# A change to a kernel

A Trainium2 kernel in raw Bass. Each change is traced through the code before it is run; then its result is given, and at the end why.

## The inputs

From the reference program:

~~~python
kernel_name = 'mk_conv_seq_d1_conv_nchw1024_r2_447b41'
_drawn_inputs = setup_inputs
def setup_inputs(seed: int=0):
    np.random.seed(seed)
    _w = jnp.asarray
    def _rec_inputs():
        import jax
        import jax.numpy as jnp
        _gk = jax.random.key(seed)
        x = -4.65e-05 + 0.9999 * jax.random.normal(jax.random.fold_in(_gk, 1), (8, 512, 32, 48), jnp.float32)
        return x
    x = _rec_inputs()
    def _L0_conv_setup():
        import jax, jax.numpy as jnp
        import numpy as np
        EPS = 1e-12
        key = jax.random.key(seed)
        k1, k2, k3, k4 = jax.random.split(key, 4)
        B, C, H, W_sp = (8, 512, 32, 48)
        N = 40
        x = jax.random.normal(k1, (B, C, H, W_sp), dtype=jnp.float32)
        centroids = jax.random.normal(k2, (N, C), dtype=jnp.float32)
        W = jax.random.normal(k3, (C, C), dtype=jnp.float32) * 0.02
        b = jax.random.normal(k4, (C,), dtype=jnp.float32) * 0.02
        return {'x': x, 'centroids': centroids, 'W': W, 'b': b}
    _L0_conv_all = _L0_conv_setup()
    _L0_conv_in = {k: v for k, v in _L0_conv_all.items() if k in ('centroids', 'W', 'b')}
    del _L0_conv_all
    return {'x': x, 'L0_conv_centroids': _L0_conv_in['centroids'], 'L0_conv_W': _L0_conv_in['W'], 'L0_conv_b': _L0_conv_in['b']}
def setup_inputs(seed=0):
    import zlib
    import numpy as np
    out = dict(_drawn_inputs(seed))
    spreads = {}
    factors = {}
    for name, (base, spread) in spreads.items():
        noise = np.random.default_rng([zlib.crc32(name.encode()), seed]).standard_normal(out[name].shape)
        drawn = base * np.exp(spread * noise) if base else spread * noise
        out[name] = jnp.asarray(drawn.astype(out[name].dtype))
    for name, factor in factors.items():
        out[name] = (out[name] * factor).astype(out[name].dtype)
    return out
~~~

## The kernel

This version passes the check below. Lines that stand in the diff are not repeated here, as marked.

~~~python
from contextlib import ExitStack
import numpy as np
import concourse.bass as bass
from concourse import mybir
F32 = mybir.dt.float32
F32R = mybir.dt.float32r
BF16 = mybir.dt.bfloat16
ALU = mybir.AluOpType
ACT = mybir.ActivationFunctionType
AXIS_X = mybir.AxisListType.X
P = 128
BATCH, C, HW, N = 8, 512, 32 * 48, 40
KC = C // P
UNIT = 512
PARTS = HW // UNIT
UNITS = BATCH * PARTS
TILES = UNIT // P
Q = 4
QT = UNIT // Q
BLK = 32
NPAD = 64
HALF = TILES // 2
COPIES = 3
NK = COPIES * N
LAG = 2
EPS = 1e-12
class Step:
    def __init__(self, i, base):
        self.i, self.base = i, base
    def plus(self, n):
        return Step(self.i, self.base + n)
    def times(self, per, plus):
        fixed = per * self.base + plus
        return fixed if self.i is None else self.i * (2 * per) + fixed
def wait(eng, sem, value):
    if isinstance(value, int) and value <= 0:
        return
    eng.wait_ge(sem, value)
def build(nc, x, cent, w, bias, out):
    ctx = ExitStack()
    with ctx:
        def sb(name, shape, dt):
            return ctx.enter_context(nc.sbuf_tensor(name, shape, dt))
        def sem(name):
            return ctx.enter_context(nc.semaphore(name))
        X = [sb(f"x{j}", [P, KC, HW], F32) for j in range(2)]
        XS = [sb(f"xs{j}", [P, C // BLK, QT], F32) for j in range(2)]
# ... lines 48 to 87 stand in the diff
        main = [ctx.enter_context(nc.psum_tensor(f"main{j}", [P, UNIT], F32)) for j in range(2)]
        gat = ctx.enter_context(nc.psum_tensor("gat", [P, 2, UNIT], F32))
        fa = ctx.enter_context(nc.psum_tensor("fa", [P, 2, UNIT], F32))
        fb = ctx.enter_context(nc.psum_tensor("fb", [P, 2, UNIT], F32))
        simP = [fa[:, 0, 0:256], fa[:, 1, 0:256], fa[:, 0, 256:512]]
        simT = fb[:, :, :].rearrange("p a (s h n) -> p (a s h) n", h=2, n=NPAD)
        ohP = fa[:, :, :].rearrange("p a n -> p (a n)").bitcast(BF16)
        sumP, copP = fb[:, 0, :], fb[0:NK, 1, :]
        x_in = [[sem(f"x_in{j}_{u}") for u in range(PARTS)] for j in range(2)]
# ... lines 97 to 102 stand in the diff
        wT_ps, wh_done, wl_done = sem("wt_ps"), sem("wh_done"), sem("wl_done")
# ... lines 104 to 114 stand in the diff
        x_blocks = x.rearrange("b (m j) s -> b j m s", j=BLK)
        out_rows = out.rearrange("b (k p) s -> b p k s", p=P)
        block = ctx.enter_context(nc.Block())
        def wT(k):
            return (main[0][:, :], main[1][:, :], gat[:, 0, :], gat[:, 1, :])[k]
        def par(b, p=0):
            return (b.base + p) % 2
        def conv_unit(b, p):
            d, q = divmod(p - LAG, PARTS)
            bm = b.plus(d)
            return bm, q, bm.i is not None or 0 <= bm.base < BATCH
        def images(eng, body, lo=1, hi=BATCH - 1):
            for n in range(lo):
                body(Step(None, n))
            pairs = (hi - lo) // 2
            with eng.Fori(0, pairs) as i:
                body(Step(i, lo))
                body(Step(i, lo + 1))
            for n in range(lo + 2 * pairs, BATCH):
                body(Step(None, n))
        def index(b):
            return slice(b.base, b.base + 1) if b.i is None else bass.ds(b.times(1, 0), 1)
# ... lines 137 to 143 stand in the diff
            def load_xs(b, u):
                wait(sp, tr_done, b.times(PARTS, u - 1))
                for q in range(Q):
                    at = u * UNIT + q * QT
                    sp.dma_start(XS[par(b, u)][q * BLK:(q + 1) * BLK, :, :],
                                 x_blocks[index(b), :, :, at:at + QT].rearrange("b j m s -> (b j) m s")
                                 ).then_inc(xs_in[par(b, u)], 16)
            def store(b, p):
                bm, u, there = conv_unit(b, p)
                if not there:
                    return
                wait(sp, relu_done, b.times(KC * PARTS, KC * (p - LAG + 1)))
                sp.dma_start(out_rows[index(bm), :, :, u * UNIT:(u + 1) * UNIT].rearrange("b p k s -> (b p) k s"),
                             OUT[par(b, p - LAG)][:, :, :]).then_inc(out_done[par(b, p - LAG)], 16)
            def body(b):
                n1, n2 = b.plus(1), b.plus(2)
                has1 = b.i is not None or n1.base < BATCH
                has2 = b.i is not None or n2.base < BATCH
                store(b.plus(-1), PARTS - 1)
                if has1:
                    load_x(n1, 2)
                    load_xs(n1, 2)
                if has2:
                    load_xs(n2, 0)
                store(b, 0)
                if has2:
                    load_x(n2, 0)
                    load_xs(n2, 1)
                store(b, 1)
                if has2:
# ... lines 174 to 188 stand in the diff
            load_xs(second, 0)
            load_xs(second, 1)
            images(sp, body, 1, BATCH - 2)
            end = Step(None, BATCH)
            store(end.plus(-1), PARTS - 1)
            store(end, 0)
            store(end, 1)
            for j in range(2):
                sp.wait_ge(out_done[j], 16 * (UNITS // 2))
# ... lines 198 to 234 stand in the diff
        def _(dve):
            v_ = nc.vector
            def transpose_unit(b, u):
                wait(dve, xs_in[par(b, u)], unit_loads(b, u))
                wait(dve, c_done, b.times(1, 0))
                v_.transpose(XT[:, u, :, :].rearrange("p t (m j) -> p m t j", j=BLK),
                             XS[par(b, u)][:, :, :]).then_inc(tr_done, 1)
            def unit_loads(b, u):
                fixed = 16 * Q * ((PARTS * b.base + u) // 2 + 1)
                return fixed if b.i is None else b.i * (16 * Q * PARTS) + fixed
            def argmax(b):
                shape = [P, PARTS * TILES, N]
                sims = simT[:, 0:PARTS * TILES, 0:N]
                steps = 4
                wait(dve, simT_done, b.times(1, 1))
                wait(dve, oh_done, b.times(1, 0))
                v_.tensor_reduce(best[:, :], sims, AXIS_X, ALU.max).then_inc(arg_step, 1)
                wait(dve, arg_step, b.times(steps, 1))
                v_.tensor_tensor(tie[:, :, :], sims, best[:, :].unsqueeze(2).to_broadcast(shape),
                                 ALU.is_ge).then_inc(arg_step, 1)
                wait(dve, arg_step, b.times(steps, 2))
                v_.tensor_tensor(rank[:, :, :], tie[:, :, :], weight[:, :].unsqueeze(1).to_broadcast(shape),
                                 ALU.mult).then_inc(arg_step, 1)
                wait(dve, arg_step, b.times(steps, 3))
                v_.tensor_reduce(first[:, :], rank[:, :, :], AXIS_X, ALU.max).then_inc(arg_step, 1)
                wait(dve, arg_step, b.times(steps, 4))
                wait(dve, c_done, b.times(1, 0))
                wait(dve, oh3_done, b.times(1, 0))
                v_.tensor_tensor(oh[:, :, 0:N], rank[:, :, :], first[:, :].unsqueeze(2).to_broadcast(shape),
                                 ALU.is_equal).then_inc(oh_done, 1)
            def averages(b):
                steps = 6
                wait(dve, ohT_done, b.times(1, 1))
                wait(dve, g_ready, b.times(1, 0))
                v_.tensor_scalar(count1[:, :], count[:, :], 1.0, None, ALU.max).then_inc(avg_step, 1)
                wait(dve, avg_step, b.times(steps, 1))
                v_.reciprocal(rcount[:, :], count1[:, :]).then_inc(avg_step, 1)
                wait(dve, avg_step, b.times(steps, 2))
# ... lines 273 to 287 stand in the diff
                wait(dve, hi_done, b.times(PARTS, p - 1))
                wait(dve, lo_done, b.times(PARTS, p - 1))
                k = slice(2 * half, 2 * half + 2)
                v_.tensor_tensor(Z[par(b, p)][:, k, :], gat[:, :, :], X[par(b)][:, k, p * UNIT:(p + 1) * UNIT],
                                 ALU.subtract).then_inc(z_done, 1)
            def scale_delta(b, p):
                z = Z[par(b, p)]
# ... lines 295 to 300 stand in the diff
                j = par(b, p)
                v_.tensor_tensor(YL[j][:, :, :], Z[j][:, :, :], YH[j][:, :, :].bitcast(F32),
                                 ALU.subtract).then_inc(lo_done, 1)
            def body(b):
                nxt = b.plus(1)
                there = b.i is not None or nxt.base < BATCH
                for p in range(PARTS):
                    before, q = (b, p - 1) if p else (b.plus(-1), PARTS - 1)
                    delta(b, p, 0)
                    if there and p == 0:
                        transpose_unit(nxt, 0)
                    if there and p == 1:
                        transpose_unit(nxt, 2)
                    delta(b, p, 1)
                    if there and p == 0:
# ... lines 316 to 324 stand in the diff
            for n in range(N):
                last = v_.memset(weight[:, n:n + 1], float(NPAD - n))
            last.then_inc(const_done, 1)
            v_.memset(cnorm, 0.0).then_inc(craw_done, 1)
            dve.wait_ge(cstat_done, 2)
            s = lambda c: cstat[0:N, c:c + 1]
            v_.tensor_scalar(s(2), s(1), EPS, None, ALU.max).then_inc(cstat_done, 1)
            dve.wait_ge(cstat_done, 3)
            v_.reciprocal(s(3), s(2)).then_inc(cstat_done, 1)
            dve.wait_ge(cstat_done, 4)
            v_.scalar_tensor_tensor(out=s(4), in0=s(0), scalar=s(3), in1=s(2),
                                    op0=ALU.mult, op1=ALU.add).then_inc(cstat_done, 1)
            dve.wait_ge(cstat_done, 5)
            v_.tensor_scalar(s(5), s(4), 0.5, EPS, ALU.mult, ALU.max).then_inc(cstat_done, 1)
            dve.wait_ge(cstat_done, 6)
            v_.reciprocal(s(6), s(5)).then_inc(cstat_done, 1)
            dve.wait_ge(cstat_done, 7)
# ... lines 342 to 354 stand in the diff
        @block.scalar
        def _(act):
# ... lines 357 to 363 stand in the diff
                wait(act, one_done, b.times(PARTS, p + 1))
# ... lines 365 to 373 stand in the diff
                j = par(b, p - LAG)
                wait(act, main_done, b.times(KC * PARTS, KC * (p - LAG) + o + 1))
                if o == 0:
                    fixed = 16 * ((PARTS * b.base + p - LAG) // 2)
                    wait(act, out_done[j], fixed if b.i is None else b.i * (16 * PARTS) + fixed)
                a_.activation(OUT[j][:, o, :], main[o % 2][:, :], ACT.Relu, bias=bcol[:, o:o + 1]
                              ).then_inc(relu_done, 1)
# ... lines 381 to 386 stand in the diff
            def copy_onehot(b):
                wait(act, oh_done, b.times(1, 1))
                wait(act, ohP_done, b.times(1, 0))
                a_.activation(oh3[:, :, :, :], oh[:, :, 0:N].unsqueeze(2).to_broadcast(
                    [P, PARTS * TILES, COPIES, N]), ACT.Copy).then_inc(oh3_done, 1)
            def evacuate_onehot(b):
                wait(act, ohP_done, b.times(1, 1))
                wait(act, g_ready, b.times(1, 0))
                wait(act, gat_done, b.times(KC * PARTS, -KC * PARTS))
                a_.activation(ohT[par(b)][:, :], ohP[0:NK, 0:HW], ACT.Copy, accum_out=count[:, :]
                              ).then_inc(ohT_done, 1)
# ... lines 398 to 404 stand in the diff
                for p in range(PARTS):
                    before, q = (b, p - 1) if p else (b.plus(-1), PARTS - 1)
                    if before.i is not None or before.base >= 0:
                        relu(before, q, 3)
# ... lines 409 to 423 stand in the diff
                        copy_sums(nxt)
                    relu(b, p, 2)
                    exp(b, p)
                    if there and p == 1:
                        copy_onehot(nxt)
            act.wait_ge(c_in, 16)
            a_.activation(csq[0:N, :], craw[0:N, :], ACT.Square, accum_out=cstat[0:N, 0:1]).then_inc(cstat_done, 1)
            act.wait_ge(cstat_done, 1)
            a_.activation(cstat[0:N, 1:2], cstat[0:N, 0:1], ACT.Sqrt).then_inc(cstat_done, 1)
# ... lines 433 to 448 stand in the diff
            relu(end, 0, 0)
            high(end.plus(-1), PARTS - 1)
            for o in (1, 2, 3):
                relu(end, 0, o)
            for o in range(KC):
                relu(end, 1, o)
        @block.tensor
        def _(pe):
            t_ = nc.tensor
            def similarities(b, u):
                loaded = 16 * (b.base // 2 + 1)
                wait(pe, x_in[par(b)][u], loaded if b.i is None else b.i * 16 + loaded)
                wait(pe, ohT_done, b.times(1, 0))
                if u == 2:
                    wait(pe, simS_done, b.times(PARTS, 1))
                rows = X[par(b)]
                for k in range(KC):
                    for h in range(2):
                        toks = rows[:, k, u * UNIT:(u + 1) * UNIT].rearrange("p (q s) -> p q s", q=Q)
                        last = t_.matmul(simP[u][NPAD * h:NPAD * (h + 1), :], cnT[:, k, :],
                                         toks[:, :, h * HALF * BLK:(h + 1) * HALF * BLK],
                                         start=(k == 0), stop=(k == KC - 1))
                last.then_inc(a_done, 1)
            def transpose_sims(b):
                wait(pe, simS_done, b.times(PARTS, PARTS))
                wait(pe, g_ready, b.times(1, 0))
                for u in range(PARTS):
                    for t in range(HALF):
                        s = u * HALF + t
                        last = t_.transpose(fb[:, s // 4, (s % 4) * P:(s % 4 + 1) * P], simS[:, u, t, :], ident[:, :])
                last.then_inc(simT_done, 1)
            def slot(u, t):
                return (u * HALF + t % HALF) * 2 + t // HALF
            def transpose_onehot(b):
                wait(pe, oh3_done, b.times(1, 1))
                wait(pe, simS_done, b.times(PARTS, PARTS))
                for u in range(PARTS):
                    for t in range(TILES):
                        dst = ohP[0:NK, u * UNIT:(u + 1) * UNIT].rearrange("n (q t i) -> n q t i", q=Q, t=TILES)
                        last = t_.transpose(dst[:, :, t, :], oh3[:, slot(u, t), :, :].rearrange("p r n -> p (r n)"),
                                            identb[:, :])
                last.then_inc(ohP_done, 1)
            def sum_clusters(b, units):
                if units[0] == 0:
                    wait(pe, oh_done, b.times(1, 1))
                wait(pe, tr_done, b.times(PARTS, units[-1] + 1))
                for u in units:
                    for t in range(HALF):
                        for h in range(2):
                            tile = HALF * h + t
                            last = t_.matmul(sumP[NPAD * h:NPAD * (h + 1), :], oh[:, slot(u, tile), :],
                                             XT[:, u, tile, :], start=(u == 0 and t == 0),
                                             stop=(u == PARTS - 1 and t == HALF - 1))
# ... lines 502 to 510 stand in the diff
                if half == 0:
                    wait(pe, exp_done, b.times(PARTS, p))
                    wait(pe, z_done, b.times(2 * PARTS, 2 * p))
                else:
                    wait(pe, z_done, b.times(2 * PARTS, 2 * p + 1))
                for j in range(2):
                    k = 2 * half + j
                    t_.matmul(gat[:, j, :], G[:, k * P:(k + 1) * P], ohT[par(b)][:, p * UNIT:(p + 1) * UNIT],
# ... lines 519 to 526 stand in the diff
                j = par(b, p - LAG)
                if o == 0:
                    wait(pe, hi_done, b.times(PARTS, p - LAG + 1))
                    wait(pe, lo_done, b.times(PARTS, p - LAG + 1))
                wait(pe, relu_done, b.times(KC * PARTS, KC * (p - LAG) + o - 1))
                cols = slice(o * P, (o + 1) * P)
                for k in range(KC):
                    t_.matmul(main[o % 2][:, :], WH[:, k, cols], YH[j][:, k, :], start=(k == 0), stop=False)
                    t_.matmul(main[o % 2][:, :], WH[:, k, cols], YL[j][:, k, :], start=False, stop=False)
                    last = t_.matmul(main[o % 2][:, :], WL[:, k, cols], YH[j][:, k, :], start=False,
                                     stop=(k == KC - 1))
                last.then_inc(main_done, 1)
            def body(b):
# ... lines 540 to 546 stand in the diff
                        similarities(nxt, 2)
                    if there and p == 2:
# ... lines 549 to 555 stand in the diff
                        sum_clusters(nxt, [1, 2])
                    convolve(b, p, 1)
                    if there and p == 1:
                        transpose_sims(nxt)
                    convolve(b, p, 2)
                    if there and p == 2:
                        add_halves(nxt)
                    sum_squares(b, p)
                    convolve(b, p, 3)
            pe.wait_ge(const_done, 7)
            pe.wait_ge(ident_done, 6)
            pe.wait_ge(cn_done, 1)
            for k in range(KC):
# ... lines 569 to 579 stand in the diff
                similarities(b0, u)
# ... lines 581 to 586 stand in the diff
            end = Step(None, BATCH)
            for p in range(LAG):
                for o in range(KC):
                    convolve(end, p, o)
def kernel(x, L0_conv_centroids, L0_conv_W, L0_conv_b):
    import concourse.bacc as bacc
    from concourse.bass_utils import run_bass_kernel_spmd
    nc = bacc.Bacc("TRN2", target_bir_lowering=False, num_devices=1)
    x = np.asarray(x)
    shape = x.shape
    arrays = {
        "x": np.ascontiguousarray(x).reshape(BATCH, C, HW),
        "centroids": np.ascontiguousarray(L0_conv_centroids),
        "w": np.ascontiguousarray(L0_conv_W),
        "bias": np.ascontiguousarray(L0_conv_b),
    }
    args = [nc.dram_tensor(n, a.shape, F32, kind="ExternalInput").ap() for n, a in arrays.items()]
    out = nc.dram_tensor("out", (BATCH, C, HW), F32, kind="ExternalOutput").ap()
    build(nc, *args, out)
    got = run_bass_kernel_spmd(nc, [arrays], core_ids=[0])
    return got.results[0]["out"].reshape(shape)
~~~

## The check

Each version is built for the chip and then run in the instruction-level simulator with its race detector on. The run must end, and the outputs must be finite and agree with the reference within bounds. A version can fail by a data race, a semaphore race, a deadlock, NaN or inf, wrong values, a read of memory that it has not written, or a refusal by the build. The simulator fills memory that was never written with NaN and refuses most reads of bytes that still belong to an earlier tile.

## Change 1, to the kernel above

~~~diff
--- before.py
+++ after.py
@@ -48,40 +48,46 @@
         XT = sb("xt", [P, PARTS, TILES, C], F32)
         Z = [sb(f"z{j}", [P, KC, UNIT], F32) for j in range(2)]
         SQ = sb("sq", [P, KC, UNIT], F32)
+        SH = sb("sh", [P, UNIT], F32R)
+        SL = sb("sl", [P, UNIT], F32R)
         YH = [sb(f"yh{j}", [P, KC, UNIT], F32R) for j in range(2)]
         YL = [sb(f"yl{j}", [P, KC, UNIT], F32R) for j in range(2)]
         WH = sb("wh", [P, KC, C], F32R)
         WL = sb("wl", [P, KC, C], F32R)
         OUT = [sb(f"o{j}", [P, KC, UNIT], F32) for j in range(2)]
         alpha = sb("alpha", [P, UNIT], F32)
-        simS = sb("sim_s", [P, PARTS, HALF, P], F32)
+        work = sb("work", [P, 2, C], F32)
+        simS = work[:, :, :].rearrange("p a c -> p (a c)")[:, 0:PARTS * HALF * P].rearrange(
+            "p (u t s) -> p u t s", u=PARTS, t=HALF)
+        avg, rest = work[0:NK, 0, :], work[0:NK, 1, :]
         oh = sb("oh", [P, PARTS * TILES, NPAD], F32)
         oh3 = sb("oh3", [P, PARTS * TILES, COPIES, N], BF16)
         ohT = [sb(f"oht{j}", [NK, HW], BF16) for j in range(2)]
-        sums = sb("sums", [P, C], F32)
-        avg = sb("avg", [NK, C], F32)
-        rest = sb("rest", [NK, C], F32)
-        part1 = sb("part1", [NK, C], BF16)
-        part2 = sb("part2", [NK, C], BF16)
+        sumsH = sb("sums_h", [P, C], F32R)
+        sumsL = sb("sums_l", [P, C], F32R)
+        tie_part = sb("tie_part", [P, C], BF16)
+        part = tie_part[0:NK, :]
+        tie = tie_part[:, 0:PARTS * TILES * N].rearrange("p (t n) -> p t n", n=N)
         G = sb("g", [NK, C], BF16)
         count = sb("count", [NK, 1], F32)
         count1 = sb("count1", [NK, 1], F32)
         rcount = sb("rcount", [NK, 1], F32)
         best = sb("best", [P, PARTS * TILES], F32)
-        tie = sb("tie", [P, PARTS * TILES, N], BF16)
         rank = sb("rank", [P, PARTS * TILES, N], BF16)
         first = sb("first", [P, PARTS * TILES], BF16)
         cnT = sb("cn_t", [P, KC, NPAD], F32)
+        warm = sb("warm", [P, 1], F32)
         bcol = sb("bcol", [P, KC], F32)
         ident = sb("ident", [P, P], F32)
         identb = sb("identb", [P, P], BF16)
-        ones = sb("ones", [P, P], F32)
-        select = sb("select", [P, COPIES, N], F32)
+        ones = sb("ones", [P, P], F32R)
+        select = sb("select", [P, COPIES, N], F32R)
         weight = sb("weight", [P, N], BF16)
         below2 = sb("below2", [NK, 1], F32)
         below3 = sb("below3", [NK, 1], F32)
         cstat = sb("cstat", [NPAD, 8], F32)
         Wraw = OUT[0]
+        select0 = OUT[1][:, 0, 0:NK].rearrange("p (r n) -> p r n", r=COPIES)
         craw = SQ[0:NPAD, 0, :]
         cnorm = SQ[0:NPAD, 1, :]
         csq = SQ[0:NPAD, 2, :]
@@ -97,6 +103,7 @@
         xs_in = [sem(f"xs_in{j}") for j in range(2)]
         w_in, c_in, b_in = sem("w_in"), sem("c_in"), sem("b_in")
         out_done = [sem(f"out_done{j}") for j in range(2)]
+        warm_done = sem("warm_done")
         const_done, ident_done = sem("const_done"), sem("ident_done")
         craw_done, cstat_done, cn_done, cnT_ps, cnT_done = (
             sem("craw_done"), sem("cstat_done"), sem("cn_done"), sem("cnt_ps"), sem("cnt_done"))
@@ -104,11 +111,14 @@
         a_done, simS_done, simT_done = sem("a_done"), sem("sims_done"), sem("simt_done")
         arg_step, oh_done, oh3_done = sem("arg_step"), sem("oh_done"), sem("oh3_done")
         ohP_done, ohT_done = sem("ohp_done"), sem("oht_done")
-        tr_done, c_done, sums_done, cop_done = sem("tr_done"), sem("c_done"), sem("sums_done"), sem("cop_done")
+        tr_done, c_done, cop_done = sem("tr_done"), sem("c_done"), sem("cop_done")
+        sumsH_done, sumsL_done = sem("sumsh_done"), sem("sumsl_done")
         avg_step, g_ready = sem("avg_step"), sem("g_ready")
-        gat_done, z_done, sq_done, add_step, s_done = (
-            sem("gat_done"), sem("z_done"), sem("sq_done"), sem("add_step"), sem("s_done"))
-        one_done, exp_done, za_done, y_done = sem("one_done"), sem("exp_done"), sem("za_done"), sem("y_done")
+        gat_done, z_done, sq_done = sem("gat_done"), sem("z_done"), sem("sq_done")
+        add01_done, add23_done, s_done, sh_done, sl_done = (
+            sem("add01_done"), sem("add23_done"), sem("s_done"), sem("sh_done"), sem("sl_done"))
+        y01_done, y23_done = sem("y01_done"), sem("y23_done")
+        one_done, exp_done, za_done = sem("one_done"), sem("exp_done"), sem("za_done")
         hi_done, lo_done, main_done, relu_done = (
             sem("hi_done"), sem("lo_done"), sem("main_done"), sem("relu_done"))
         x_rows = x.rearrange("b (k p) s -> b p k s", p=P)
@@ -137,7 +147,8 @@
         @block.sync
         def _(sp):
             def load_x(b, u):
-                wait(sp, y_done, b.times(PARTS, u + 1 - 2 * PARTS))
+                wait(sp, y01_done, b.times(PARTS, u + 1 - 2 * PARTS))
+                wait(sp, y23_done, b.times(PARTS, u + 1 - 2 * PARTS))
                 sp.dma_start(X[par(b)][:, :, u * UNIT:(u + 1) * UNIT],
                              x_rows[index(b), :, :, u * UNIT:(u + 1) * UNIT].rearrange("b p k s -> (b p) k s")
                              ).then_inc(x_in[par(b)][u], 16)
@@ -174,15 +185,14 @@
                     load_x(n2, 1)
             sp.dma_start(craw[0:N, :], cent).then_inc(c_in, 16)
             first_image = Step(None, 0)
-            load_x(first_image, 0)
-            sp.dma_start(Wraw[:, :, :], w.rearrange("(k p) c -> p k c", p=P)).then_inc(w_in, 16)
-            load_x(first_image, 1)
+            for u in range(PARTS):
+                load_x(first_image, u)
             load_xs(first_image, 0)
-            load_x(first_image, 2)
             load_xs(first_image, 1)
             with nc.allow_non_contiguous_dma(reason="512 bias values, once"):
                 sp.dma_start(bcol[:, :], bias.rearrange("(k p) -> p k", p=P)).then_inc(b_in, 16)
             load_xs(first_image, 2)
+            sp.dma_start(Wraw[:, :, :], w.rearrange("(k p) c -> p k c", p=P)).then_inc(w_in, 16)
             second = first_image.plus(1)
             load_x(second, 0)
             load_x(second, 1)
@@ -198,37 +208,36 @@
         @block.gpsimd
         def _(pool):
             pool.memset(ident[:, :], 0.0).then_inc(ident_done, 1)
-            pool.memset(ones[:, :], 1.0).then_inc(const_done, 1)
-            pool.memset(select[:, :, :], 0.0).then_inc(ident_done, 1)
+            pool.memset(ones[:, :].bitcast(F32), 1.0).then_inc(const_done, 1)
+            pool.memset(select0[:, :, :], 0.0).then_inc(ident_done, 1)
             pool.memset(below2[:, :], 0.0).then_inc(ident_done, 1)
             pool.memset(below3[:, :], 0.0).then_inc(ident_done, 1)
             pool.wait_ge(ident_done, 4)
             pool.affine_select(out=ident[:, :], in_=ident[:, :], compare_op=ALU.not_equal, fill=1.0,
                                base=0, pattern=[[-1, P]], channel_multiplier=1).then_inc(ident_done, 1)
-            pool.affine_select(out=select[:, :, :], in_=select[:, :, :], compare_op=ALU.not_equal, fill=1.0,
+            pool.affine_select(out=select0[:, :, :], in_=select0[:, :, :], compare_op=ALU.not_equal, fill=1.0,
                                base=0, pattern=[[0, COPIES], [-1, N]], channel_multiplier=1).then_inc(ident_done, 1)
             for m, rows in ((below2, N), (below3, 2 * N)):
                 pool.affine_select(out=m[:, :], in_=m[:, :], compare_op=ALU.is_gt, fill=-1.0,
                                    base=rows, pattern=[[0, 1]], channel_multiplier=-1).then_inc(const_done, 1)
             pool.wait_ge(ident_done, 6)
-            pool.affine_select(out=select[:, :, :], in_=select[:, :, :], compare_op=ALU.not_equal, fill=1.0,
+            pool.affine_select(out=select0[:, :, :], in_=select0[:, :, :], compare_op=ALU.not_equal, fill=1.0,
                                base=-NPAD, pattern=[[0, COPIES], [-1, N]], channel_multiplier=1
-                               ).then_inc(const_done, 1)
+                               ).then_inc(ident_done, 1)
             pool.tensor_copy(identb[:, :], ident[:, :]).then_inc(const_done, 1)
+            pool.wait_ge(ident_done, 7)
+            pool.tensor_copy(select[:, :, :], select0[:, :, :]).then_inc(const_done, 1)
             def y_add(b, p):
                 wait(pool, za_done, b.times(PARTS, p + 1))
-                z = Z[par(b, p)]
-                pool.tensor_tensor(z[:, :, :], z[:, :, :], X[par(b)][:, :, p * UNIT:(p + 1) * UNIT],
-                                   ALU.add).then_inc(y_done, 1)
+                z = Z[par(b, p)][:, 0:2, :]
+                pool.tensor_tensor(z, z, X[par(b)][:, 0:2, p * UNIT:(p + 1) * UNIT], ALU.add).then_inc(y01_done, 1)
             def body(b):
                 for p in range(PARTS):
                     before, q = (b, p - 1) if p else (b.plus(-1), PARTS - 1)
                     if before.i is not None or before.base >= 0:
                         y_add(before, q)
-                    wait(pool, sq_done, b.times(2 * PARTS, 2 * p + 2))
-                    pool.tensor_tensor(SQ[:, 0:2, :], SQ[:, 0:2, :], SQ[:, 2:4, :], ALU.add).then_inc(add_step, 1)
-                    wait(pool, add_step, b.times(PARTS, p + 1))
-                    pool.tensor_tensor(SQ[:, 0, :], SQ[:, 0, :], SQ[:, 1, :], ALU.add).then_inc(s_done, 1)
+                    wait(pool, sq_done, b.times(2 * PARTS, 2 * p + 1))
+                    pool.tensor_tensor(SQ[:, 0, :], SQ[:, 0, :], SQ[:, 1, :], ALU.add).then_inc(add01_done, 1)
             images(pool, body)
             y_add(Step(None, BATCH - 1), PARTS - 1)
         @block.vector
@@ -273,15 +282,15 @@
                 wait(dve, cop_done, b.times(1, 1))
                 v_.tensor_scalar(avg[:, :], copP, rcount[:, :], None, ALU.mult).then_inc(avg_step, 1)
                 wait(dve, avg_step, b.times(steps, 3))
-                v_.tensor_copy(part1[:, :], avg[:, :]).then_inc(avg_step, 1)
+                v_.tensor_copy(part[:, :], avg[:, :]).then_inc(avg_step, 1)
                 wait(dve, avg_step, b.times(steps, 4))
-                v_.scalar_tensor_tensor(out=rest[:, :], in0=part1[:, :], scalar=below2[:, :], in1=avg[:, :],
+                v_.scalar_tensor_tensor(out=rest[:, :], in0=part[:, :], scalar=below2[:, :], in1=avg[:, :],
                                         op0=ALU.mult, op1=ALU.add).then_inc(avg_step, 1)
                 wait(dve, avg_step, b.times(steps, 5))
-                v_.tensor_copy(part2[:, :], rest[:, :]).then_inc(avg_step, 1)
+                v_.tensor_copy(part[:, :], rest[:, :]).then_inc(avg_step, 1)
                 wait(dve, avg_step, b.times(steps, 6))
                 wait(dve, gat_done, b.times(KC * PARTS, 0))
-                v_.scalar_tensor_tensor(out=G[:, :], in0=part2[:, :], scalar=below3[:, :], in1=rest[:, :],
+                v_.scalar_tensor_tensor(out=G[:, :], in0=part[:, :], scalar=below3[:, :], in1=rest[:, :],
                                         op0=ALU.mult, op1=ALU.add).then_inc(g_ready, 1)
             def delta(b, p, half):
                 wait(dve, gat_done, b.times(KC * PARTS, KC * p + 2 * half + 2))
@@ -295,6 +304,23 @@
                 wait(dve, exp_done, b.times(PARTS, p + 1))
                 v_.tensor_tensor(z[:, :, :], z[:, :, :], alpha[:, :].unsqueeze(1).to_broadcast([P, KC, UNIT]),
                                  ALU.mult).then_inc(za_done, 1)
+                wait(dve, za_done, b.times(PARTS, p + 1))
+                v_.tensor_tensor(z[:, 2:4, :], z[:, 2:4, :], X[par(b)][:, 2:4, p * UNIT:(p + 1) * UNIT],
+                                 ALU.add).then_inc(y23_done, 1)
+            def add_squares(b, p):
+                wait(dve, sq_done, b.times(2 * PARTS, 2 * p + 2))
+                v_.tensor_tensor(SQ[:, 2, :], SQ[:, 2, :], SQ[:, 3, :], ALU.add).then_inc(add23_done, 1)
+                wait(dve, add23_done, b.times(PARTS, p + 1))
+                wait(dve, add01_done, b.times(PARTS, p + 1))
+                v_.tensor_tensor(SQ[:, 0, :], SQ[:, 0, :], SQ[:, 2, :], ALU.add).then_inc(s_done, 1)
+            def low_sum(b, p):
+                wait(dve, sh_done, b.times(PARTS, p + 1))
+                wait(dve, one_done, b.times(PARTS, p))
+                v_.tensor_tensor(SL[:, :], SQ[:, 0, :], SH[:, :].bitcast(F32), ALU.subtract).then_inc(sl_done, 1)
+            def low_clusters(b):
+                wait(dve, sumsH_done, b.times(1, 1))
+                wait(dve, cop_done, b.times(1, 0))
+                v_.tensor_tensor(sumsL[:, :], sumP, sumsH[:, :].bitcast(F32), ALU.subtract).then_inc(sumsL_done, 1)
             def low(b, p):
                 wait(dve, hi_done, b.times(PARTS, p + 1))
                 wait(dve, main_done, b.times(KC * PARTS, KC * (p - 1)))
@@ -316,9 +342,12 @@
                         transpose_unit(nxt, 1)
                     if before.i is not None or before.base >= 0:
                         low(before, q)
+                    add_squares(b, p)
+                    low_sum(b, p)
                     if there and p == 1:
                         argmax(nxt)
                     if there and p == 2:
+                        low_clusters(nxt)
                         averages(nxt)
                     scale_delta(b, p)
             v_.memset(oh[:, :, :], 0.0).then_inc(const_done, 1)
@@ -342,13 +371,14 @@
             dve.wait_ge(craw_done, 1)
             v_.tensor_scalar(cnorm[0:N, :], craw[0:N, :], s(6), None, ALU.mult).then_inc(cn_done, 1)
             transpose_unit(Step(None, 0), 0)
+            dve.wait_ge(const_done, 8)
+            argmax(Step(None, 0))
+            transpose_unit(Step(None, 0), 1)
+            transpose_unit(Step(None, 0), 2)
+            low_clusters(Step(None, 0))
             for k in range(KC):
                 dve.wait_ge(wh_done, k + 1)
                 v_.tensor_tensor(WL[:, k, :], wT(k), WH[:, k, :].bitcast(F32), ALU.subtract).then_inc(wl_done, 1)
-            transpose_unit(Step(None, 0), 1)
-            transpose_unit(Step(None, 0), 2)
-            dve.wait_ge(const_done, 7)
-            argmax(Step(None, 0))
             averages(Step(None, 0))
             images(dve, body)
             low(Step(None, BATCH - 1), PARTS - 1)
@@ -357,7 +387,7 @@
             a_ = nc.scalar
             def square(b, p, half):
                 wait(act, z_done, b.times(2 * PARTS, 2 * p + half + 1))
-                wait(act, one_done, b.times(PARTS, p))
+                wait(act, sl_done, b.times(PARTS, p))
                 k = slice(2 * half, 2 * half + 2)
                 a_.activation(SQ[:, k, :], Z[par(b, p)][:, k, :], ACT.Square).then_inc(sq_done, 1)
             def exp(b, p):
@@ -365,9 +395,14 @@
                 wait(act, za_done, b.times(PARTS, p))
                 a_.activation(alpha[:, :], gat[:, 0, :], ACT.Exp, scale=-1.0 / C).then_inc(exp_done, 1)
             def high(b, p):
-                wait(act, y_done, b.times(PARTS, p + 1))
+                wait(act, y01_done, b.times(PARTS, p + 1))
+                wait(act, y23_done, b.times(PARTS, p + 1))
                 wait(act, main_done, b.times(KC * PARTS, KC * (p - 1)))
                 a_.activation(YH[par(b, p)][:, :, :], Z[par(b, p)][:, :, :], ACT.Copy).then_inc(hi_done, 1)
+            def high_sum(b, p):
+                wait(act, s_done, b.times(PARTS, p + 1))
+                wait(act, one_done, b.times(PARTS, p))
+                a_.activation(SH[:, :], SQ[:, 0, :], ACT.Copy).then_inc(sh_done, 1)
             def relu(b, p, o):
                 if not conv_unit(b, p)[2]:
                     return
@@ -381,6 +416,7 @@
             def copy_sims(b, u):
                 wait(act, a_done, b.times(PARTS, u + 1))
                 wait(act, simT_done, b.times(1, 0))
+                wait(act, g_ready, b.times(1, 0))
                 a_.activation(simS[:, u, :, :].rearrange("p t (q i) -> p q t i", q=Q),
                               simP[u].rearrange("p (q t i) -> p q t i", q=Q, t=HALF), ACT.Copy
                               ).then_inc(simS_done, 1)
@@ -398,7 +434,7 @@
             def copy_sums(b):
                 wait(act, c_done, b.times(1, 1))
                 wait(act, cop_done, b.times(1, 0))
-                a_.activation(sums[:, :], sumP, ACT.Copy).then_inc(sums_done, 1)
+                a_.activation(sumsH[:, :], sumP, ACT.Copy).then_inc(sumsH_done, 1)
             def body(b):
                 nxt = b.plus(1)
                 there = b.i is not None or nxt.base < BATCH
@@ -409,15 +445,16 @@
                     square(b, p, 0)
                     if there and p == 1:
                         copy_sims(nxt, 2)
+                    if before.i is not None or before.base >= 0:
+                        high(before, q)
                     relu(b, p, 0)
                     square(b, p, 1)
                     if there and p == 0:
                         copy_sims(nxt, 0)
                     if there and p == 2:
                         evacuate_onehot(nxt)
-                    if before.i is not None or before.base >= 0:
-                        high(before, q)
                     relu(b, p, 1)
+                    high_sum(b, p)
                     if there and p == 0:
                         copy_sims(nxt, 1)
                     if there and p == 2:
@@ -433,16 +470,17 @@
             act.wait_ge(cnT_ps, 1)
             a_.activation(cnT[:, :, :], fb[:, 0, 0:KC * NPAD].rearrange("p (k n) -> p k n", k=KC),
                           ACT.Copy).then_inc(cnT_done, 1)
+            b0 = Step(None, 0)
+            for u in range(PARTS):
+                copy_sims(b0, u)
+            a_.activation(warm[:, :], cnT[:, 0, 0:1], ACT.Exp).then_inc(warm_done, 1)
+            copy_onehot(b0)
+            evacuate_onehot(b0)
+            copy_sums(b0)
             for k in range(KC):
                 act.wait_ge(wT_ps, k + 1)
                 a_.activation(WH[:, k, :], wT(k), ACT.Copy).then_inc(wh_done, 1)
             act.wait_ge(b_in, 16)
-            b0 = Step(None, 0)
-            for u in range(PARTS):
-                copy_sims(b0, u)
-            copy_onehot(b0)
-            evacuate_onehot(b0)
-            copy_sums(b0)
             images(act, body, 3)
             end = Step(None, BATCH)
             relu(end.plus(-1), PARTS - 1, 3)
@@ -502,9 +540,11 @@
                 if units[-1] == PARTS - 1:
                     last.then_inc(c_done, 1)
             def add_halves(b):
-                wait(pe, sums_done, b.times(1, 1))
-                t_.matmul(copP, select[:, :, :].rearrange("p r n -> p (r n)"), sums[:, :],
-                          start=True, stop=True).then_inc(cop_done, 1)
+                wait(pe, sumsH_done, b.times(1, 1))
+                wait(pe, sumsL_done, b.times(1, 1))
+                rows = select[:, :, :].rearrange("p r n -> p (r n)")
+                t_.matmul(copP, rows, sumsH[:, :], start=True, stop=False)
+                t_.matmul(copP, rows, sumsL[:, :], start=False, stop=True).then_inc(cop_done, 1)
             def gather(b, p, half):
                 wait(pe, g_ready, b.times(1, 1))
                 wait(pe, ohT_done, b.times(1, 1))
@@ -519,8 +559,10 @@
                               start=True, stop=True).then_inc(gat_done, 1)
             def sum_squares(b, p):
                 wait(pe, z_done, b.times(2 * PARTS, 2 * p + 2))
-                wait(pe, s_done, b.times(PARTS, p + 1))
-                t_.matmul(gat[:, 0, :], ones[:, :], SQ[:, 0, :], start=True, stop=True).then_inc(one_done, 1)
+                wait(pe, sh_done, b.times(PARTS, p + 1))
+                wait(pe, sl_done, b.times(PARTS, p + 1))
+                t_.matmul(gat[:, 0, :], ones[:, :], SH[:, :], start=True, stop=False)
+                t_.matmul(gat[:, 0, :], ones[:, :], SL[:, :], start=False, stop=True).then_inc(one_done, 1)
             def convolve(b, p, o):
                 if not conv_unit(b, p)[2]:
                     return
@@ -540,7 +582,10 @@
                 nxt = b.plus(1)
                 there = b.i is not None or nxt.base < BATCH
                 for p in range(PARTS):
+                    alone = not conv_unit(b, p)[2]
                     gather(b, p, 0)
+                    if alone:
+                        gather(b, p, 1)
                     if there and p == 0:
                         similarities(nxt, 0)
                     if there and p == 1:
@@ -549,7 +594,8 @@
                         transpose_onehot(nxt)
                         sum_clusters(nxt, [0])
                     convolve(b, p, 0)
-                    gather(b, p, 1)
+                    if not alone:
+                        gather(b, p, 1)
                     if there and p == 0:
                         similarities(nxt, 1)
                     if there and p == 2:
@@ -562,18 +608,13 @@
                         add_halves(nxt)
                     sum_squares(b, p)
                     convolve(b, p, 3)
-            pe.wait_ge(const_done, 7)
+            pe.wait_ge(const_done, 8)
             pe.wait_ge(ident_done, 6)
             pe.wait_ge(cn_done, 1)
             for k in range(KC):
                 last = t_.transpose(fb[:, 0, k * NPAD:(k + 1) * NPAD], cnorm[:, k * P:(k + 1) * P],
                                     ident[0:NPAD, 0:NPAD])
             last.then_inc(cnT_ps, 1)
-            pe.wait_ge(w_in, 16)
-            for k in range(KC):
-                for o in range(KC):
-                    last = t_.transpose(wT(k)[:, o * P:(o + 1) * P], Wraw[:, o, k * P:(k + 1) * P], ident[:, :])
-                last.then_inc(wT_ps, 1)
             b0 = Step(None, 0)
             pe.wait_ge(cnT_done, 1)
             for u in range(PARTS):
@@ -581,6 +622,11 @@
             transpose_sims(b0)
             transpose_onehot(b0)
             sum_clusters(b0, [0, 1, 2])
+            pe.wait_ge(w_in, 16)
+            for k in range(KC):
+                for o in range(KC):
+                    last = t_.transpose(wT(k)[:, o * P:(o + 1) * P], Wraw[:, o, k * P:(k + 1) * P], ident[:, :])
+                last.then_inc(wT_ps, 1)
             add_halves(b0)
             pe.wait_ge(wl_done, KC)
             images(pe, body)
~~~

### Trace

1. Hunks in order.
   - Allocations: `SH`, `SL`, `sumsH`, `sumsL`, `warm`, `work` and `tie_part` are new. `simS`, `avg` and `rest` become views of `work`; `part` and `tie` become views of `tie_part`; `ones` and `select` become F32R; `select0` is a view of `OUT[1]`.
   - Semaphores: `sumsH_done`, `sumsL_done`, `add01_done`, `add23_done`, `sh_done`, `sl_done`, `y01_done`, `y23_done` and `warm_done` replace `sums_done`, `add_step` and `y_done`.
   - Sync queue: `load_x` waits on two semaphores; the `Wraw` load moves behind the first image.
   - GpSimd: constants are rebuilt through `select0`; `y_add` covers two of four k; one square addition remains.
   - Vector: `part` is reused; `scale_delta` adds k 2:4; `add_squares`, `low_sum` and `low_clusters` are new; the prologue is reordered with `dve.wait_ge(const_done, 8)`.
   - Scalar: `high_sum` and a warm Exp are added; `high` moves earlier; `copy_sims` waits on `g_ready`; the prologue is reordered.
   - Tensor: two-part F32R sums, an `alone` branch, `pe.wait_ge(const_done, 8)`, and the W transposes moved after `sum_clusters`.

2. Space. The large tensors, X to `alpha` with SH and SL, come to 49152+16384+24576+16384+8192+4096+32768+16384+16384+2048 = 186368 bytes per partition. `work` 4096, `oh` 3072, `oh3` 2880, `ohT` 6144, the two sums 4096, `tie_part` 1024 and `G` 1024 bring it to 208704. The rest is 12+48+960+24+1024+4+16+512+256+512+480+80+8+32 = 3968, total 212672. The Trainium skill's SBUF page leaves about 208 KiB, 212992 bytes, after the descriptor scratch. The margin is 320 bytes. Rounding each small tensor up to 32 bytes adds 224, giving 212896, which still fits. The allocator's exact rounding is not printed, so a small doubt stays.

3. Does `const_done` reach 8? The increments in the new version, all of them in printed lines:
   - `pool.memset(ones[:, :].bitcast(F32), 1.0).then_inc(const_done, 1)`: 1.
   - The loop over `((below2, N), (below3, 2 * N))`, one each: 3.
   - `pool.tensor_copy(identb[:, :], ident[:, :]).then_inc(const_done, 1)`: 4.
   - `pool.tensor_copy(select[:, :, :], select0[:, :, :]).then_inc(const_done, 1)`: 5.
   - `v_.memset(oh[:, :, :], 0.0).then_inc(const_done, 1)`: 6.
   - `last.then_inc(const_done, 1)` after the `weight` loop; it stands outside the loop, so once: 7.

4. Is the count of 7 right against the earlier constant? The old code had ones 1, masks 2, the last `select` affine_select 1, identb 1, oh 1, weight 1: 7, and the old waits were 7. The change moves the last `affine_select` from `const_done` to `ident_done` (`+ ).then_inc(ident_done, 1)`) and adds one `const_done` with the copy. Net change zero. The left-out regions of the listing are all covered by the hunks, and none holds another increment of `const_done`. `cnorm` increments `craw_done`, and `warm` increments `warm_done`. The final value is 7.

5. Who waits for 8? `pe.wait_ge(const_done, 8)` is the first instruction on the Tensor queue, and `dve.wait_ge(const_done, 8)` stands before `argmax(Step(None, 0))`. Neither can be met with the value stuck at 7, and nothing behind them raises it: the Vector and GpSimd increments all come earlier in program order.

6. Do the constant producers themselves finish? GpSimd: `ident_done` gets ident, select0, below2, below3 = 4, so `wait_ge(ident_done, 4)` passes; two selects make 6, then `wait_ge(ident_done, 6)` passes; the third makes 7, and `wait_ge(ident_done, 7)` passes. So 5 increments of `const_done` land from there, and 2 from Vector before its first wait. The hang is not caused by them.

7. What stops behind it? The Tensor queue never issues the `cnorm` transposes, so `cnT_ps` stays 0 and Scalar stops at `act.wait_ge(cnT_ps, 1)`. Vector does `transpose_unit(Step(None, 0), 0)` once `xs_in[0]` reaches 64, giving `tr_done` 1, then stops. Sync passes `load_xs(first_image, 2)` (needs `tr_done` 1), issues the W load, then stops in `load_xs(second, 0)`, which needs 3·1+0-1 = 2. GpSimd enters `body` and waits `sq_done` 1, never raised. All five queues are blocked.

8. Could something fail earlier, before that hang? `select0` in `OUT[1]` is touched only by GpSimd, chained through `ident_done` 4, 6 and 7; the first `relu` into `OUT[1]` is far later. `Wraw` is `OUT[0]`, and its DMA meets no other early access. `craw` is row 0 of `SQ`, `cnorm` row 1, `csq` row 2, and Vector's early chain over them is unchanged. `transpose_unit` reads `XS[0]` after `xs_in[0]` reaches 64; the next load into `XS[0]`, unit 2, waits `tr_done` 1. XS unit 1 goes to the other slot. No race or unwritten read shows in the prefix.

9. Are the new operands legal at build? GpSimd reads and writes only SBUF, `select`, `ones`, `Z` and `SQ` among it. `low_clusters` has one PSUM input, `sumP`, with `sumsH` in SBUF, within the one-PSUM-input rule of the Trainium skill's PSUM page. The F32R matmuls take F32R on both sides, `ones` with `SH`/`SL` and `select` with `sumsH`/`sumsL`. `ones` is filled through an F32 bitcast; whether a builder check objects to that producer is not stated in the Trainium skill. The `tie` view needs 12·40 = 480 of 512 BF16 elements, and `simS` 768 of 1024 floats.

10. Later accesses, briefly. `work` is reused by `copy_sims` after `g_ready` of the preceding image, which follows the last read of `rest`. `SQ` is rewritten by `square` only after `sl_done`, which follows `sh_done`. The `copP` group of two matmuls opens and closes back to back. `gat[:, 0, :]` likewise takes SH then SL in succession. These would matter only if execution got that far.

11. Is there a cycle even without the count? In the prologue `argmax` precedes transposes 1 and 2, while Tensor's `sum_clusters` needs `tr_done` 3 only after `transpose_sims` and `transpose_onehot`. `transpose_onehot` needs `oh3_done`, which follows `argmax`. That order closes, so the count is the sole cause of the stop.

12. Weighing. The unmet wait is certain on every schedule: at most 7 increments against 8 in `pe.wait_ge(const_done, 8)`, the first Tensor instruction. The remaining doubts are the narrow space margin and the bitcast memset at build. The forecast is a hang, with the Tensor queue blocked at its first wait and the other engines behind it.

Verdict before the run: it deadlocks (chance of passing: 3 in 100).

### Result

The version was refused by the build.

~~~text
AssertionError: ran out of SBUF while allocating tensor below3 (dt.float32[120, 1]); need 4B, have 28B (base=229316, top=229344)
  line 651, in kernel: build(nc, *args, out)
  line 87, in build: below3 = sb("below3", [NK, 1], F32)
  line 43, in sb: return ctx.enter_context(nc.sbuf_tensor(name, shape, dt))
~~~

## Trying a fix

The message refuses `below3`: it needs 4B and 28B remain from base 229316 to top 229344. Bytes alone would fit, so the start likely rounds up to 32: `below2` took 229312 to 229316, and the next multiple is 229344, the top itself. `cstat`, 32 bytes, still follows, so 64 bytes are missing. `SH`, `SL`, the second sum and `warm` set it off; step 2 assumed too much room. Five one-column tensors, `count`, `count1`, `rcount`, `below2` and `below3`, each cost a 32-byte slot for 4 bytes. As columns of one tensor they cost one slot, and no large buffer changes. Steps 3 to 6 also hold: `const_done` ends at 7, so both waits for 8 would then hang and must ask for 7.

~~~diff
--- before.py
+++ after.py
@@ -70,7 +70,6 @@
         tie = tie_part[:, 0:PARTS * TILES * N].rearrange("p (t n) -> p t n", n=N)
         G = sb("g", [NK, C], BF16)
-        count = sb("count", [NK, 1], F32)
-        count1 = sb("count1", [NK, 1], F32)
-        rcount = sb("rcount", [NK, 1], F32)
+        small = sb("small", [NK, 5], F32)
+        count, count1, rcount, below2, below3 = (small[:, j:j + 1] for j in range(5))
         best = sb("best", [P, PARTS * TILES], F32)
         rank = sb("rank", [P, PARTS * TILES, N], BF16)
@@ -84,6 +83,4 @@
         select = sb("select", [P, COPIES, N], F32R)
         weight = sb("weight", [P, N], BF16)
-        below2 = sb("below2", [NK, 1], F32)
-        below3 = sb("below3", [NK, 1], F32)
         cstat = sb("cstat", [NPAD, 8], F32)
         Wraw = OUT[0]
@@ -372,5 +369,5 @@
             v_.tensor_scalar(cnorm[0:N, :], craw[0:N, :], s(6), None, ALU.mult).then_inc(cn_done, 1)
             transpose_unit(Step(None, 0), 0)
-            dve.wait_ge(const_done, 8)
+            dve.wait_ge(const_done, 7)
             argmax(Step(None, 0))
             transpose_unit(Step(None, 0), 1)
@@ -609,5 +606,5 @@
                     sum_squares(b, p)
                     convolve(b, p, 3)
-            pe.wait_ge(const_done, 8)
+            pe.wait_ge(const_done, 7)
             pe.wait_ge(ident_done, 6)
             pe.wait_ge(cn_done, 1)
~~~

With 32-byte slots, `small` replaces three slots before `below2` and both mask slots, so `cstat` runs from 229248 to 229280, 64 bytes below the top. The columns share no bytes, so their writers on three engines stay apart. Both waits for 7 cover all seven increments, the copied `select` included. The prologue and loop orders close when walked through. What remains is the F32R `ones` filled through a bitcast, and the accuracy of the two-part sums. Chance of passing: 83 in 100.

The patched version passed the check.

The pass confirms that the five columns in `small` fit and work. The 32-byte slots stay inferred, and since the build stopped first, no run showed the hang; the waits for 7 were not tested alone. The patch cures both faults and gives up no overlap or part of the change. `warm` is `[P, 1]` and `small` has only `NK` rows, so `warm` could become another column only if `small` were given `P` rows. The patched version was not run on a chip.

## Why change 1 failed

The deciding rule is capacity: all tensors held at the same time, with each start rounded up, have to fit in the partition below the build's own top. Before the change the padded total was 1120 bytes smaller. The growth is 4096 for `SH` and `SL`, 2048 for the split sums and 32 for `warm`, less 5056 from sharing.

The second fault's rule: a wait is met only if the increments can reach its count.

On a chip. The build refuses this version, so no program exists and nothing reaches a chip.

The trace in hindsight. Step 2 went wrong. Its sums, 212672 plus 224 of rounding, are right. But it took "about 208 KiB, 212992 bytes" as an exact limit, and said "which still fits" on 96 bytes. The Trainium skill's SBUF page gives that figure only as approximate. If slots are padded to 32 bytes, 160 bytes less were available. With so little room, the six four-byte tensors were the place to look.

Step 12 then set the run-time wait above the space doubt, although a build refusal comes before any run.

The hang of steps 3 to 7 is a second fault in the printed code. No run reached it. The patched version does not have it, because both waits read `const_done, 7`.

To carry over. When a change adds SBUF tensors and the padded total comes within a few hundred bytes of an approximate limit, treat a build refusal as open and rank it before any run-time fault. Count each separately allocated four-byte tensor at its padded size.
